# A change to a kernel

A Trainium2 kernel in raw Bass. Each change is traced through the code before it is run; then its result is given, and at the end why.

## The inputs

From the reference program:

~~~python
kernel_name = 'mk_conv_attn_hybrid_d2_conv_nchw256_r2_cb2fa0'
~~~

The reference program's inputs, by name, type and shape:

~~~text
x: float32 [8, 128, 32, 32]
L0_conv_wq: float32 [128, 128]
L0_conv_gq: float32 [128]
L0_conv_bq: float32 [128]
L0_conv_wkv: float32 [256, 128]
L0_conv_gkv: float32 [256]
L0_conv_bkv: float32 [256]
L0_conv_w_lepe: float32 [128, 1, 5, 5]
L0_conv_b_lepe: float32 [128]
L0_conv_w_fc1: float32 [512, 128]
L0_conv_g_fc1: float32 [512]
L0_conv_b_fc1: float32 [512]
L0_conv_w_dw: float32 [512, 1, 3, 3]
L0_conv_b_dw: float32 [512]
L0_conv_w_fc2: float32 [128, 512]
L0_conv_g_fc2: float32 [128]
L0_conv_b_fc2: float32 [128]
L1_attn_Wq: float32 [128, 128]
L1_attn_bq: float32 [128]
L1_attn_Wk: float32 [128, 128]
L1_attn_bk: float32 [128]
L1_attn_Wv: float32 [128, 128]
L1_attn_bv: float32 [128]
L1_attn_Wo: float32 [128, 128]
L1_attn_bo: float32 [128]
L1_ffn_router_w: float32 [8, 128]
L1_ffn_w1: float32 [8, 128, 128]
L1_ffn_b1: float32 [8, 128]
L1_ffn_w2: float32 [8, 128, 128]
L1_ffn_b2: float32 [8, 128]
~~~

## The kernel

This version passes the check below. Parts that the changes do not touch are left out, as marked.

~~~python
from contextlib import ExitStack
import concourse.bass as bass
from concourse import mybir
F32 = mybir.dt.float32
F32R = mybir.dt.float32r
U32 = mybir.dt.uint32
ALU = mybir.AluOpType
ACT = mybir.ActivationFunctionType
AX = mybir.AxisListType
IMAGES, C, SIDE = 8, 128, 32
TOK = SIDE * SIDE
HALF = TOK // 2
WIN_SIDE = SIDE // 2
WINS = WIN_SIDE * WIN_SIDE
WTILES = WINS // 128
PX = 4
SLOTS = 4
KEYS = SLOTS * PX
HEADS_A, CH_A = 8, 16
SCALE_A = float(C) ** -0.5
LSIDE = SIDE + 4
TAPS5 = 25
GROUPS = 4
# ... lines 24 to 27 left out
DIAGONALS = QUADS * 3
WEIGHT_DMAS = 2 + 4 * (3 + 1) + 4 * (1 + PAIRS)
HEADS_C, CH_C = 4, 32
TT = TOK // 128
UNITS = TT * HEADS_C
AHEAD = 3
P_BUFFERS = AHEAD
# ... lines 35 to 38 left out
EXPERTS = 8
# ... lines 40 to 47 left out
COLUMN = {}
_at = 0
for _name, _width in SECTIONS:
    COLUMN[_name] = (_at, _width)
    _at += _width
PACKED = _at
class Ring:
    def __init__(self, entries, slots):
        self.place, self.uses = {}, [0] * slots
        for i, name in enumerate(entries):
            s = i % slots
            self.place[name] = (s, self.uses[s])
            self.uses[s] += 1
    def slot(self, name):
        return self.place[name][0]
# ... lines 63 to 84 stand in the diff
        self.entries, self.early = entries, early
    def turn(self, name, n):
        s, k = self.place[name]
        on_slot = [other for other in self.early if self.place[other][0] == s]
        if name in self.early:
            if isinstance(n, int) and n == 0:
                return on_slot.index(name) + 1
            n = n - 1
        turn = n * self.uses[s] + k + 1 + len(on_slot)
        if isinstance(n, int) and n == IMAGES - 1:
            turn -= sum(self.entries.index(other) < self.entries.index(name) for other in on_slot)
        return turn
# ... lines 97 to 120 left out
        if e in (NEXT_IMAGE, NEXT_IMAGE + 1):
            order.append(("fc1", e - NEXT_IMAGE))
    return order
ORDER_B = main_order()
# ... lines 125 to 136 stand in the diff
        def sb(name, shape, dt=F32):
            return ctx.enter_context(nc.sbuf_tensor(name, shape, dt))
        def sem(name):
            return ctx.enter_context(nc.semaphore(name))
        W = sb("W", [128, PACKED])
        def w(name, a=0, b=None):
            at, width = COLUMN[name]
            return W[:, at + a:at + (width if b is None else b)]
        def col(name, i=0):
            return w(name, i, i + 1)
        X = sb("X", [128, TOK])
        Q = sb("Q", [128, WTILES, PX, C])
        KV = sb("KV", [128, WTILES, PX, 2 * C])
        V_PAD = sb("V_PAD", [128, LSIDE, LSIDE])
        KVSEL = sb("KVSEL", [128, WTILES, KEYS, 2 * C])
# ... lines 152 to 169 stand in the diff
        STACKED = sb("STACKED", [128, 2 * HEADS_C * TOK])
        QS = STACKED[:, 0:HEADS_C * TOK].rearrange("p (h n) -> p h n", h=HEADS_C)
        KS = STACKED[:, HEADS_C * TOK:2 * HEADS_C * TOK].rearrange("p (h n) -> p h n", h=HEADS_C)
        H1_PAD = sb("H1_PAD", [128, 2, MSIDE, MSIDE])
        STD = sb("STD", [128, 2, TT // 2])
        PT = sb("PT", [128, TURNED_BUFFERS, TT, 128])
        H2 = PT[:, 0:GROUPS].rearrange("p g t q -> p (g t q)").rearrange("p (a q n) -> p a q n", a=PAIRS, q=4)
        TN = sb("TN", [128, TOK])
        SQ = sb("SQ", [128, TOK])
        ATT = SQ
# ... lines 180 to 185 stand in the diff
        RT = TN[:, HALF + 2 * C:HALF + 3 * C]
        ACC = PT[:, GROUPS]
        spare = PT[:, GROUPS + 1].rearrange("p t q -> p (t q)")
        PROBS, BEST, BEST_AT, COMB, PICK = (
            spare[:, i * TT * EXPERTS:(i + k) * TT * EXPERTS] for i, k in ((0, 1), (1, 1), (2, 1), (3, 1), (4, 2)))
        PROBS, BEST, BEST_AT, COMB = (v.rearrange("p (t e) -> p t e", t=TT) for v in (PROBS, BEST, BEST_AT, COMB))
# ... lines 192 to 196 left out
        COMB_T = PT[0:EXPERTS, GROUPS - 1].rearrange("p t q -> p (t q)")
        psA = [ctx.enter_context(nc.psum_tensor(f"psA{i}", [128, HALF], F32)) for i in range(2)]
        psB = [ctx.enter_context(nc.psum_tensor(f"psB{i}", [128, 2 * HALF], F32)) for i in range(3)]
        weights_in = sem("weights_in")
        unpermuted = sem("unpermuted")
        ready = sem("ready")
        x_in, raster_in, out_done = sem("x_in"), sem("raster_in"), sem("out_done")
        a_ready = [sem(f"a_ready{i}") for i in range(2)]
        a_free = [sem(f"a_free{i}") for i in range(2)]
# ... lines 206 to 216 stand in the diff
        table_loaded = sem("table_loaded")
        high_ready, qk_ready, vt_ready = sem("high_ready"), sem("qk_ready"), sem("vt_ready")
        scaled_ready, p_ready = sem("scaled_ready"), sem("p_ready")
        rx_ready, att_ready = sem("rx_ready"), sem("att_ready")
        sum_ready, rsub_ready, rexp_ready = sem("sum_ready"), sem("rsub_ready"), sem("rexp_ready")
        comb_ready, combt_ready = sem("comb_ready"), sem("combt_ready")
        acc_ready, hg_ready, out_ready = sem("acc_ready"), sem("hg_ready"), sem("out_ready")
        fences = {e: sem(f"fence_{e}") for e in ("DVE", "Pool", "SP", "PE")}
        dve_a1, dve_a2, dve_b = sem("dve_a1"), sem("dve_a2"), sem("dve_b")
# ... lines 226 to 233 stand in the diff
        @block.sync
        def _(sp):
            def load_x(m):
                sp.dma_start(X[:], x_by_window[bass.ds(m, 1)].rearrange("a c n -> (a c) n")).then_inc(x_in, 16)
            def load_raster(m):
                if not (isinstance(m, int) and m == 0):
                    sp.wait_ge(x1_ready, m)
# ... lines 241 to 245 left out
            def store_table(m):
                sp.wait_ge(kv_ready, m + 1)
                fence(sp)
                for t in range(WTILES):
                    if not (isinstance(m, int) and m == 0):
                        sp.wait_ge(kvsel_in[t], 16 * SLOTS * m)
                sp.dma_start(table_rows, KV[:].rearrange("p t x c -> p t (x c)")).then_inc(table_in, 16)
# ... lines 253 to 259 stand in the diff
                store_out(n)
                if after is not None:
                    x_is_free(after)
                    load_x(after)
            sp.dma_start(W[:], packed).then_inc(weights_in, 16)
            sp.dma_start(PROD[:, 0:512], gains[:, 0:512]).then_inc(weights_in, 16)
            load_x(0)
            for q in range(4):
                rows = slice(32 * q, 32 * q + 32)
# ... lines 269 to 271 left out
                at = COLUMN["g_fc1"][0]
                sp.dma_start(FC1_COLS[rows], packed[:, at:at + 2 * GROUPS].rearrange("(c q) k -> q c k", q=4)[q]
                             ).then_inc(weights_in, 16)
            for block in range(4):
                rows = slice(32 * block, 32 * block + 32)
                at = COLUMN["b_dw"][0]
                sp.dma_start(DW_STAGE[rows], packed[:, at:at + GROUPS].rearrange("(q c) g -> c q g", q=4)
                             ).then_inc(weights_in, 16)
                at = COLUMN["fc2"][0]
                for pair in range(PAIRS):
                    g = 2 * pair + block % 2
                    sp.dma_start(FC2[rows, 4 * pair:4 * pair + 4], packed[:, at + C * g:at + C * g + C].rearrange(
                        "(q c) n -> c q n", q=4)).then_inc(weights_in, 16)
            load_raster(0)
# ... lines 286 to 301 stand in the diff
            def two_halves(ps, lhs, rhs, **kw):
                for h in range(2):
                    mm = pe.matmul(ps[:, h * HALF:(h + 1) * HALF], lhs, rhs[:, h * HALF:(h + 1) * HALF], **kw)
# ... lines 305 to 310 left out
            def a_project(m, t, p):
                if t == 0 and p == 0:
                    pe.wait_ge(x_in, 16 * (m + 1))
                ps, done = open_a(("qkv", t, p), m)
                at = p * WINS + t * 128
                pe.matmul(ps[:, 0:384], X[:, at:at + 128], w("wqkv"), **whole).then_inc(done, 1)
            def a_values(m, h):
                ps, done = open_a(("v", h), m)
                pe.matmul(ps[:], w("wqkv", 256, 384), X[:, h * HALF:(h + 1) * HALF], **whole).then_inc(done, 1)
            def a_windows(m):
                pe.wait_ge(xsum_ready, m + 1)
                ps, done = open_a("windows", m)
                pe.matmul(ps[:, 0:WINS], w("wqkv", 0, 128), X_SUM4, **whole)
                pe.matmul(ps[:, WINS:2 * WINS], w("wqkv", 128, 256), X_SUM4, **whole).then_inc(done, 1)
            def a_logits(m):
                pe.wait_ge(win_ready, 2 * (m + 1))
                ps, done = open_a("logits", m)
                for t in range(WTILES):
# ... lines 329 to 339 stand in the diff
                for t in range(WTILES):
                    for p in range(PX):
                        a_project(m, t, p)
# ... lines 343 to 444 left out
            def start_completed(n):
                s = RING_B.slot("start")
                pe.wait_ge(combt_ready, n + 1)
                for t in range(TT):
                    cols = slice(t * 128, (t + 1) * 128)
                    mm = pe.matmul(psB[s][:, cols], COMB_T[:, cols], w("b2")[0:EXPERTS], start=False,
                                   stop=t % (TT // 2) == TT // 2 - 1)
                mm.then_inc(b_ready[s], 1)
            def times_values(c, part, n):
                s = RING_A.slot(("pv", c))
                if part == 0:
# ... lines 456 to 458 left out
                    for u in range(last + 1 - AHEAD, last + 1) if c == TT - 1 else [last]:
                        slot = RING_B.slot(("turned", u))
                        pe.wait_ge(b_free[slot], RING_B.turn(("turned", u), n) + 1)
                    pe.wait_ge(a_free[s], RING_A.turn(("pv", c), n))
                for t in range(part * TT // HEADS_C, (part + 1) * TT // HEADS_C):
                    for h in range(HEADS_C):
                        rows = slice(CH_C * h, CH_C * (h + 1))
                        pe.matmul(psA[s][rows, 0:128], V[:, t, rows], PT[:, (HEADS_C * c + h) % TURNED_BUFFERS, t, :],
                                  start=t == 0, stop=t == TT - 1)
                if part == HEADS_C - 1:
                    pe.wait_ge(rx_ready, TT * n + c + 1)
                    for h in range(HEADS_C):
                        mm = pe.matmul(psA[s][CH_C * h:CH_C * (h + 1), 128:256], L[:, c, h:h + 1].broadcast_to([128, CH_C]),
                                       ident, **whole)
                    mm.then_inc(a_ready[s], 1)
            def behind(u, n):
                c, part = divmod(u, HEADS_C)
# ... lines 476 to 482 stand in the diff
                        emit(name, second)
                    if name[0] == "scores" and name[1] >= AHEAD:
                        behind(name[1] - AHEAD, n)
# ... lines 486 to 502 left out
                    if name == ("hidden", 1):
                        start_completed(n)
                        if first is not None:
                            for t, p in PROJECTIONS_AFTER["start completed"]:
                                a_project(first, t, p)
# ... lines 508 to 513 stand in the diff
                emit(name, 0)
            a_first_half(1)
            with pe.Fori(0, IMAGES - 2) as n:
                stages_b_to_d(n, n + 1, n + 2)
            stages_b_to_d(IMAGES - 2, IMAGES - 1, None)
            stages_b_to_d(IMAGES - 1, None, None)
# ... lines 520 to 527 stand in the diff
                    for wx in range(2):
                        act.activation(V_PAD[:, 2 + hy:2 + hy + SIDE:2, 2 + wx:2 + wx + SIDE:2],
                                       psA[s][:, wx * WINS:(wx + 1) * WINS].rearrange("c (j i) -> c j i", i=WIN_SIDE),
                                       ACT.Identity, bias=col("bv_a")).then_inc(v_ready, 1)
                    act.wait_ge(v_ready, PX * m + 2 * hy + 2)
                    act.sem_inc(a_free[s], 1)
            def a_windows(m):
                s = RING_A.slot("windows")
                act.wait_ge(a_ready[s], RING_A.turn("windows", m))
                for i, (out, bias) in enumerate(((QWIN, "bq_a"), (KWIN, "bk_a"))):
                    act.activation(out, psA[s][:, i * WINS:(i + 1) * WINS], ACT.Identity, bias=col(bias),
# ... lines 539 to 544 stand in the diff
            def evacuate(name, n, signal, *ops):
                s = RING_B.slot(name)
                act.wait_ge(b_ready[s], RING_B.turn(name, n))
# ... lines 548 to 552 left out
            def fc1(g, n):
                if g >= 2:
                    done = ("dw", 0, 1)
# ... lines 556 to 559 left out
            def dw(pair, x, n):
# ... lines 561 to 563 left out
            def centred(i, half, n):
                s = RING_B.slot(("centred", i, half))
                turn = RING_B.turn(("centred", i, half), n)
# ... lines 567 to 592 left out
            def stages_b_to_d(n, second, first):
# ... lines 594 to 601 left out
                load_table(ACT.Sqrt, 0, n)
                for half in range(2):
                    centred(0, half, n)
# ... lines 605 to 610 stand in the diff
                    for kind, stacked in (("q", QS), ("k", KS)):
                        if h == 3 and kind == "k":
                            turned(0, n)
                        s = RING_B.slot((kind, h))
                        act.wait_ge(b_ready[s], RING_B.turn((kind, h), n))
                        act.activation(stacked[0:96, h].bitcast(F32R), psB[s][0:96, :], ACT.Identity,
                                       bias=col(f"b{kind}_c", h)[0:96]).then_inc(high_ready, 1)
                exp(1, n)
                for u in range(1, UNITS):
# ... lines 620 to 627 stand in the diff
                deviation(1, 0, n)
                if first is not None:
                    a_windows(first)
# ... lines 631 to 644 left out
                for e in range(2, EXPERTS):
# ... lines 646 to 648 left out
                    if second is not None and e - 2 in (NEXT_IMAGE, NEXT_IMAGE + 1):
                        fc1(e - 2 - NEXT_IMAGE, second)
                load_table(ACT.Exp, 5, n)
            act.wait_ge(weights_in, 16 * WEIGHT_DMAS)
# ... lines 653 to 658 stand in the diff
            fc1(1, 0)
            a_windows(1)
            a_values(1)
# ... lines 662 to 666 left out
        def _(dve):
            class Chain:
                def __init__(self, counter, per_image):
                    self.counter, self.per_image = counter, per_image
                def at_image(self, n, done=0):
                    self.base, self.k = n * self.per_image, done
                def mark(self, ins):
                    self.k += 1
                    ins.then_inc(self.counter, 1)
                def settle(self):
                    if self.k:
                        dve.wait_ge(self.counter, self.base + self.k)
                def link(self, ins):
                    self.mark(ins)
                    self.settle()
# ... lines 682 to 688 stand in the diff
                chain = first_chain
# ... lines 690 to 701 stand in the diff
                    chain.mark(dve.tensor_tensor(Q[:, t, p, :], psA[s][:, 0:128], bias[:, 0:128], ALU.add))
                    chain.mark(dve.tensor_tensor(KV[:, t, p, :], psA[s][:, 128:384], bias[:, 128:384], ALU.add))
                    chain.settle()
                    dve.sem_inc(a_free[s], 1)
                    if t == WTILES - 1 and p == PX - 1:
                        dve.sem_inc(kv_ready, 1)
                        chain.check()
                def choose():
# ... lines 710 to 720 left out
                    dve.sem_inc(chosen_ready, 1)
                return [sums, choose] + [lambda t=t, p=p: rows(t, p) for t in range(WTILES) for p in range(PX)]
            def second_half(m):
                chain = second_chain(m)
                alone = isinstance(m, int) and m == 0
                def multiply_keys(t, q):
# ... lines 727 to 737 stand in the diff
                    q, half = divmod(i, 2)
                    keys = slice(half * KEYS // 2, (half + 1) * KEYS // 2)
# ... lines 740 to 794 stand in the diff
                for p in range(PX):
                    hy, wx = divmod(p, 2)
                    place = XLEPE[:].rearrange("c (j hy i wx) -> c hy j i wx", **dims)[:, hy, 8 * t:8 * t + 8, :, wx]
# ... lines 798 to 808 left out
            def stages_b_to_d(n, second, first):
                link = chain_b.link
                chain_b.at_image(n)
                steps = []
                if second is not None:
                    later_chain.at_image(second - 1)
                    steps = second_half(second)[EARLY_STEPS:]
                later = second_half(first)[:EARLY_STEPS] if first is not None else []
                front = first_half(first) if first is not None else []
                def run(queue, count):
                    for _ in range(min(count, len(queue))):
                        queue.pop(0)()
# ... lines 821 to 835 left out
                def normalise(i, half):
                    ps, free = arrived(("rstd", i, half))
                    dve.wait_ge(centred_ready, 2 * (2 * n + i) + half + 1)
                    link(dve.tensor_tensor(TN[:, columns(half)], TN[:, columns(half)], ps[:, 0:HALF], ALU.mult))
                    dve.sem_inc(free, 1)
                    dve.sem_inc(norm_ready, 1)
# ... lines 842 to 847 stand in the diff
                                             ALU.mult, ALU.max, NEGMAX[:, b, 0:1]).then_inc(free, 1)
                    negate_maximum(u)
                def negate_maximum(u):
                    s, b = RING_B.slot(("scores", u)), u % P_BUFFERS
                    dve.wait_ge(b_free[s], RING_B.turn(("scores", u), n) + 1)
                    dve.tensor_scalar(NEGMAX[:, b, 1:2], NEGMAX[:, b, 0:1], -1.0, None,
                                      ALU.mult).then_inc(scaled_ready, 1)
                def normaliser(c):
                    dve.wait_ge(p_ready, UNITS * n + HEADS_C * (c + 1))
                    dve.reciprocal(L[:, c, :], L[:, c, :]).then_inc(rx_ready, 1)
                def attended(c):
                    s = RING_A.slot(("pv", c))
                    dve.wait_ge(a_ready[s], RING_A.turn(("pv", c), n))
                    link(dve.tensor_copy(RT, psA[s][:, 128:256]))
# ... lines 862 to 868 stand in the diff
                    link(dve.scalar_tensor_tensor(out=x, in0=ps[:, columns(half)], scalar=col("b_fc2"), in1=x,
# ... lines 870 to 879 stand in the diff
                dve.sem_inc(free, 1)
                dve.sem_inc(vt_ready, 1)
                for h in range(HEADS_C):
                    for j, (kind, stacked, rows) in enumerate((("q", QS, slice(64, 96)), ("k", KS, slice(32, 64)))):
# ... lines 884 to 888 left out
                        dve.sem_inc(free, 1)
                        dve.sem_inc(qk_ready, 1)
                    if h > 0:
# ... lines 892 to 906 stand in the diff
                attended(TT - 2)
                attended(TT - 1)
                spread(1, 0)
# ... lines 910 to 920 left out
                logits = ps[:, 0:TT * EXPERTS].rearrange("p (t e) -> p t e", t=TT)
# ... lines 922 to 954 left out
                for e in range(EXPERTS):
                    ps, free = arrived(("expert", e))
                    for t in range(TT):
                        last = dve.scalar_tensor_tensor(out=ACC[:, t, :], in0=ps[:, t * 128:(t + 1) * 128],
                                                        scalar=COMB[:, t, e:e + 1], in1=ACC[:, t, :],
                                                        op0=ALU.mult, op1=ALU.add)
                    link(last)
                    dve.sem_inc(free, 1)
# ... lines 963 to 969 stand in the diff
            dve.tensor_tensor(w("wqkv"), w("wqkv"), PROD[:, 0:384], ALU.mult)
            gain = PROD[:, 384:512].unsqueeze(1).broadcast_to([128, PAIRS * 4, C])
            dve.tensor_tensor(FC2[:], FC2[:], gain, ALU.mult)
# ... lines 973 to 975 left out
            taps = PROD[:, 512:512 + GROUPS * TAPS3]
            for block in range(4):
                rows = slice(32 * block, 32 * block + 32)
                dve.tensor_copy(DW_COLS[rows], DW_STAGE[rows].rearrange("p q (a b) -> p b q a", b=2)[:, block % 2])
            for q in range(4):
                rows, shape = slice(32 * q, 32 * q + 32), [32, GROUPS * TAPS3, 32]
# ... lines 982 to 998 left out
        def _(pool):
            def gathers(m, t):
                if t == 0:
# ... lines 1002 to 1008 stand in the diff
                        KVSEL[:, t, PX * s:PX * (s + 1), :].rearrange("p x c -> p (x c)"), None, table,
                        bass.IndirectOffsetOnAxis(ap=CHOSEN[:, t, s:s + 1], axis=0)).then_inc(kvsel_in[t], 16)
            def key_product(m, t, i):
                if i == 0:
                    pool.wait_ge(kvsel_in[t], 16 * SLOTS * (m + 1))
                if t == 1 or i > 1:
                    pool.wait_ge(products_summed, products_before(m, t) + i - 1)
                q, half = divmod(i, 2)
                keys = slice(half * KEYS // 2, (half + 1) * KEYS // 2)
# ... lines 1018 to 1036 stand in the diff
                pool.sem_inc(a_free[s], 1)
            for s in range(3):
                pool.sem_inc(b_free[s], 1)
# ... lines 1040 to 1058 stand in the diff
def kernel(**inputs):
    import numpy as np
    import concourse.bacc as bacc
    from concourse.bass_utils import run_bass_kernel_spmd
# ... lines 1063 to 1070 left out
    def thrice(m):
        rows = m.shape[0]
# ... lines 1073 to 1075 left out
    dw = np.zeros((128, DIAGONALS), f32)
# ... lines 1077 to 1129 left out
~~~

## The check

Each version is built for the chip and then run in the instruction-level simulator with its race detector on. The run must end, and the outputs must be finite and agree with the reference within bounds. A version can fail by a data race, a semaphore race, a deadlock, NaN or inf, wrong values, a read of memory that it has not written, or a refusal by the build. The simulator fills memory that was never written with NaN and refuses most reads of bytes that still belong to an earlier tile. The race detector takes semaphore waits and drains, with what follows from them, as order. Queue order serves between TensorE's matmuls and transposes, except in the row-tile case below; on another engine it does not order a compute instruction's write after an earlier compute instruction's read, whatever the distance. It also counts as data races, when nothing orders them, two engines on one PSUM bank and 32-partition quadrant, reads included; two matmuls from different row tiles of one tiling mode into one bank and quadrant; and two Pool instructions in which different Q7 cores both read or both write the same 16 partitions, the cores being counted from each operand's start partition. A wait on an engine's compute instruction covers its earlier compute instructions. Most reads of SBUF or PSUM bytes last written under another tensor's name are refused, padding included.

## Change 1, to the kernel above

~~~diff
--- before.py
+++ after.py
@@ -63,22 +63,28 @@
     def turn(self, name, n):
         s, k = self.place[name]
         return n * self.uses[s] + k + 1
-class SharedRing(Ring):
-    def __init__(self, first, middle, second, slots):
-        super().__init__(first + middle + second, slots)
-        self.first, self.middle = first, middle
+class ImageRing:
+    def __init__(self, first, body, ahead, slots):
+        self.body, self.ahead = body, ahead
+        self.place = {name: i % slots for i, name in enumerate(body)}
+        self.first = first + [(name, ahead(name) - 1) for name in body if ahead(name) > 0]
+        self.emitted = self.first + [(name, n + ahead(name)) for n in range(IMAGES) for name in body
+                                     if n + ahead(name) < IMAGES]
+    def slot(self, name):
+        return self.place[name]
     def turn(self, name, m):
-        s, k = self.place[name]
-        if name in self.middle:
-            m = m + 1
-        turn = m * self.uses[s] + k + 1
-        if not (isinstance(m, int) and m == 0 and name in self.first):
-            turn = turn - sum(self.place[other][0] == s for other in self.middle)
-        if isinstance(m, int) and m == IMAGES:
-            turn -= sum(self.place[other][0] == s for other in self.first)
-        return turn
-RING_A = SharedRing(["windows", "logits"] + [("qkv", t, p) for t in range(WTILES) for p in range(PX)] + [("v", 0), ("v", 1)],
-                    [("pv", t) for t in range(TT)], [("attended", t) for t in range(WTILES)], 2)
+        s = self.place[name]
+        if isinstance(m, int):
+            before = self.emitted[:self.emitted.index((name, m)) + 1]
+            return sum(self.place[other] == s for other, _ in before)
+        on_slot = [other for other in self.body if self.place[other] == s]
+        first = sum(self.place[other] == s for other, _ in self.first)
+        return (m - self.ahead(name)) * len(on_slot) + first + on_slot.index(name) + 1
+ROUTED = ["windows", "logits"] + [("qkv", t, p) for t in range(WTILES) for p in range(PX)] + [("v", 0), ("v", 1)]
+LEPE = [("lepe", b) for b in range(2)]
+RING_A = ImageRing([(name, 0) for name in ROUTED],
+                   LEPE + [("pv", t) for t in range(TT)] + [("attended", t) for t in range(WTILES)] + ROUTED,
+                   lambda name: 2 if name in ROUTED else int(name in LEPE or name[0] == "attended"), 2)
 class EarlyRing(Ring):
     def __init__(self, entries, early, slots):
         super().__init__(entries, slots)
@@ -125,12 +131,15 @@
 RING_B = EarlyRing(ORDER_B, [("fc1", 0), ("fc1", 1)], 3)
 PROJECTIONS_AFTER = {"router": [(0, 0)], "combine": [(0, 1), (0, 2)], ("hidden", 1): [(0, 3), (1, 0)],
                      "start completed": [(1, 1), (1, 2)], ("expert", 0): [(1, 3)]}
+LEPE_PASSES = 2
+LEPE_GROUPS = [(a, tap) for a in range(LEPE_PASSES) for tap in range(TAPS5 + 1)]
+LEPE_BEFORE = {("dw", 0, 0): 12, ("dw", 1, 0): 8, "fc2": 10, ("centred", 0, 0): 6, ("var", 0, 0): 5, ("rstd", 0, 0): 6, "v": 5}
+LEPE_DMAS = 16
+VALUE_STEPS = 5 * PX
 LINKS_A1 = 20
-LINKS_A2 = 30
-EARLY_STEPS = 6
-MLP_STEPS = 20
-WINDOW_STEPS_AT = [3, 5, 8, 11, 14, 17, 19, 22, 25, 28]
-STEPS_TO_SOFTMAX = 26
+LINKS_A2 = 14
+EARLY_STEPS = 8
+LATE_STEPS = 2
 LINKS_B = 67 - 4 - TT
 def hybrid_layers(nc, x, x_by_window, packed, gains, out, table):
     with ExitStack() as ctx:
@@ -152,18 +161,21 @@
         PROD = sb("PROD", [128, KEYS * C])
         S = [sb("S", [128, PX, KEYS, HEADS_A])[:],
              KVSEL[:, 0, :, 0:PX * HEADS_A].rearrange("p k (q h) -> p q k h", q=PX)]
-        SUMS = sb("SUMS", [128, 2, PX * HEADS_A])
+        SUMS = sb("SUMS", [128, WTILES, 2, PX * HEADS_A])
         TOP = sb("TOP", [128, WTILES, 8])
         CHOSEN = sb("CHOSEN", [128, WTILES, 8], U32)
         XLEPE = sb("XLEPE", [128, TOK])
         X_SUM4, QWIN, KWIN = (PROD[:, i * WINS:(i + 1) * WINS] for i in range(3))
-        TAP = KV[:, 0].rearrange("p x c -> p (x c)")
         PRODUCTS = [KV[:, i].rearrange("p x c -> p (x c)") for i in range(2)]
+        IMAGE_0_PROD = KV[:].rearrange("p t x c -> p (t x c)")
         TAPS = PROD[:, 512:512 + GROUPS * TAPS3].rearrange("p (g dx dy) -> p g dx dy", g=GROUPS, dx=3)
         DW_STAGE = PROD[:, 576:576 + QUADS].rearrange("p (q g) -> p q g", q=4)
         FC1_STAGE = PROD[:, 1024:1024 + 128 * GROUPS].rearrange("p (g q c) -> p g q c", g=GROUPS, q=4)
         XR = sb("XR", [128, TOK])
         DIAG = sb("DIAG", [128, GROUPS * TAPS3, 32])
+        early_taps = COLUMN["fc2"][1] // 32
+        LEPE_DIAG = [w("fc2").rearrange("p (k c) -> p k c", c=32),
+                     sb("LEPE_DIAG", [128, TAPS5 - early_taps, 32])[:]]
         FC2 = sb("FC2", [128, PAIRS * 4, C])
         FC1_COLS = sb("FC1_COLS", [128, 2 * GROUPS])
         DW_COLS = sb("DW_COLS", [128, 4, PAIRS])
@@ -180,6 +192,7 @@
         V = sb("V", [128, TT, C])
         P = sb("P", [128, P_BUFFERS, TOK])
         HG = P
+        LEPE_OUT = P[:, 2]
         UNUSED = sb("UNUSED", [128, 1])
         NEGMAX = sb("NEGMAX", [128, P_BUFFERS, 2])
         L = sb("L", [128, TT, HEADS_C])
@@ -206,11 +219,12 @@
         b_ready = [sem(f"b_ready{i}") for i in range(3)]
         b_free = [sem(f"b_free{i}") for i in range(3)]
         xsum_ready, kv_ready, table_in = sem("xsum_ready"), sem("kv_ready"), sem("table_in")
-        v_ready, tap_ready, win_ready, chosen_ready = sem("v_ready"), sem("tap_ready"), sem("win_ready"), sem("chosen_ready")
+        v_ready, diag_ready, win_ready, chosen_ready = sem("v_ready"), sem("diag_ready"), sem("win_ready"), sem("chosen_ready")
         kvsel_in = [sem(f"kvsel_in{t}") for t in range(WTILES)]
         products_ready, products_summed = sem("products_ready"), sem("products_summed")
         s_ready, e_ready, attended_ready = sem("s_ready"), sem("e_ready"), sem("attended_ready")
-        pv_done, lepe_done, x1_ready = sem("pv_done"), sem("lepe_done"), sem("x1_ready")
+        pv_done, value_step, sums_ready = sem("pv_done"), sem("value_step"), sem("sums_ready")
+        lepe_copied, lepe_in, x1_ready = sem("lepe_copied"), sem("lepe_in"), sem("x1_ready")
         h1_ready, h2_ready, x2_ready = sem("h1_ready"), sem("h2_ready"), sem("x2_ready")
         centred_ready, square_ready, std_ready, rstd_ready, norm_ready = (
             sem("centred_ready"), sem("square_ready"), sem("std_ready"), sem("rstd_ready"), sem("norm_ready"))
@@ -226,8 +240,10 @@
         dve_a2_image_0 = sem("dve_a2_image_0")
         table_rows = table.rearrange("(t p) f -> p t f", p=128)
         ident = w("ident")
+        def pooled_before(m, t):
+            return 0 if isinstance(m, int) and m == 0 else WTILES * m - 1 + t
         def products_before(m, t):
-            return 2 * PX * (WTILES * (m - 1) + t)
+            return 2 * PX * pooled_before(m, t)
         def fence(engine):
             engine.sem_inc(fences[engine.engine.name], 1)
         block = ctx.enter_context(nc.Block())
@@ -253,7 +269,17 @@
             def store_out(n):
                 sp.wait_ge(out_ready, n + 1)
                 sp.dma_start(out[bass.ds(n, 1)].rearrange("a (t p) c -> p (a t) c", p=128), ACC).then_inc(out_done, 16)
-            def image_traffic(n, first, after):
+            def spread_lepe(m):
+                sp.wait_ge(lepe_copied, 2 * (m + 1))
+                for a in range(LEPE_PASSES):
+                    for b in range(2):
+                        r, at = 2 * a + b, HALF * b + 256 * a
+                        for c in range(4):
+                            sp.dma_start(XLEPE[32 * r:32 * r + 32, 256 * c:256 * c + 256],
+                                         LEPE_OUT[32 * c:32 * c + 32, at:at + 256]).then_inc(lepe_in, 16)
+            def image_traffic(n, second, first, after):
+                if second is not None:
+                    spread_lepe(second)
                 if first is not None:
                     load_raster(first)
                     store_table(first)
@@ -286,16 +312,17 @@
             store_table(0)
             x_is_free(1)
             load_x(1)
+            spread_lepe(0)
             load_raster(1)
             store_table(1)
             x_is_free(2)
             load_x(2)
             with sp.Fori(0, IMAGES - 3) as n:
-                image_traffic(n, n + 2, n + 3)
+                image_traffic(n, n + 1, n + 2, n + 3)
                 fence(sp)
-            image_traffic(IMAGES - 3, IMAGES - 1, None)
-            image_traffic(IMAGES - 2, None, None)
-            image_traffic(IMAGES - 1, None, None)
+            image_traffic(IMAGES - 3, IMAGES - 2, IMAGES - 1, None)
+            image_traffic(IMAGES - 2, IMAGES - 1, None, None)
+            image_traffic(IMAGES - 1, None, None, None)
             sp.wait_ge(out_done, 16 * (IMAGES + 1))
         @block.tensor
         def _(pe):
@@ -329,11 +356,37 @@
                     mm = pe.matmul(ps[:, t * WINS:(t + 1) * WINS], QWIN[:, t * 128:(t + 1) * 128], KWIN, **whole)
                 mm.then_inc(done, 1)
             def a_attended(m, t):
-                pe.wait_ge(attended_ready, WTILES * m + t + 1)
+                image_0 = isinstance(m, int) and m == 0
+                pe.wait_ge(attended_ready, WTILES if image_0 else WTILES * m + t + 1)
                 ps, done = open_a(("attended", t), m)
                 for p in range(PX):
                     mm = pe.transpose(ps[:, p * 128:(p + 1) * 128], Q[:, t, p, :], ident)
                 mm.then_inc(done, 1)
+            def lepe_taps(m, groups):
+                for a, tap in groups:
+                    if (a, tap) == LEPE_GROUPS[0]:
+                        pe.wait_ge(diag_ready, 8)
+                        pe.wait_ge(v_ready, PX * (m + 1))
+                        for b in range(2):
+                            pe.wait_ge(a_free[b], RING_A.turn(("lepe", b), m))
+                        fence(pe)
+                    if (a, tap) == (0, TAPS5):
+                        pe.wait_ge(raster_in, 16 * (m + 1))
+                        fence(pe)
+                    dy, dx = divmod(tap, 5)
+                    for c in range(4):
+                        for b in range(2):
+                            rows = slice(64 * a + 32 * b, 64 * a + 32 * b + 32)
+                            if tap < TAPS5:
+                                late, k = divmod(tap, early_taps)
+                                weights = LEPE_DIAG[late][rows, k, :]
+                                values = V_PAD[rows, 8 * c + dy:8 * c + dy + 8, dx:dx + SIDE]
+                            else:
+                                weights, values = ident[rows, rows], XLEPE[rows, 256 * c:256 * c + 256]
+                            mm = pe.matmul(psA[b][32 * c:32 * c + 32, 256 * a:256 * a + 256], weights, values,
+                                           start=tap == 0, stop=tap == TAPS5)
+                            if (a, tap) == LEPE_GROUPS[-1] and c == 3:
+                                mm.then_inc(a_ready[b], 1)
             def a_first_half(m):
                 a_windows(m)
                 a_logits(m)
@@ -476,7 +529,12 @@
                 if c > 0:
                     times_values(c - 1, part, n)
             def stages_b_to_d(n, second, first):
+                groups = list(LEPE_GROUPS)
                 for name in ORDER_B:
+                    if second is not None:
+                        count = LEPE_BEFORE.get(name, 0)
+                        lepe_taps(second, groups[:count])
+                        groups = groups[count:]
                     if name not in RING_B.early:
                         emit(name, n)
                     elif second is not None:
@@ -508,6 +566,7 @@
             pe.wait_ge(weights_in, 16 * WEIGHT_DMAS)
             pe.wait_ge(ready, 3)
             a_first_half(0)
+            lepe_taps(0, LEPE_GROUPS)
             for t in range(WTILES):
                 a_attended(0, t)
             for name in RING_B.early:
@@ -520,8 +579,6 @@
         @block.scalar
         def _(act):
             def a_values(m):
-                if not (isinstance(m, int) and m == 0):
-                    act.wait_ge(lepe_done, TAPS5 * m)
                 for hy in range(2):
                     s = RING_A.slot(("v", hy))
                     act.wait_ge(a_ready[s], RING_A.turn(("v", hy), m))
@@ -539,6 +596,14 @@
                                    scale=1.0 / PX).then_inc(win_ready, 1)
                 act.wait_ge(win_ready, 2 * (m + 1))
                 act.sem_inc(a_free[s], 1)
+            def lepe_copy(m):
+                if not (isinstance(m, int) and m == 0):
+                    act.wait_ge(lepe_in, 16 * LEPE_DMAS * m)
+                for b in range(2):
+                    act.wait_ge(a_ready[b], RING_A.turn(("lepe", b), m))
+                    act.activation(LEPE_OUT[:, HALF * b:HALF * b + HALF], psA[b][:], ACT.Copy).then_inc(lepe_copied, 1)
+                    act.wait_ge(lepe_copied, 2 * m + b + 1)
+                    act.sem_inc(a_free[b], 1)
             def a_exp(t, m):
                 act.wait_ge(s_ready, WTILES * m + t + 1)
                 act.activation(S[t], S[t], ACT.Exp, scale=SCALE_A).then_inc(e_ready, 1)
@@ -605,6 +670,9 @@
                 for half in range(2):
                     deviation(0, half, n)
                 load_table(ACT.Exp, 1, n)
+                if second is not None:
+                    lepe_copy(second)
+                    a_exp(1, second)
                 for h in range(HEADS_C):
                     if h == 3:
                         exp(0, n)
@@ -620,8 +688,6 @@
                     if u + 1 < UNITS:
                         exp(u + 1, n)
                     turned(u, n)
-                    if second is not None and u == WINDOW_STEPS_AT[STEPS_TO_SOFTMAX - EARLY_STEPS - MLP_STEPS] - 1:
-                        a_exp(1, second)
                     if u == PROJECTED + 3:
                         centred(1, 0, n)
                 load_table(ACT.Sqrt, 2, n)
@@ -653,6 +719,7 @@
             act.wait_ge(ready, 3)
             a_windows(0)
             a_values(0)
+            lepe_copy(0)
             a_exp(0, 0)
             a_exp(1, 0)
             fc1(0, 0)
@@ -682,7 +749,7 @@
                 def check(self):
                     assert self.k == self.per_image, (self.counter, self.k)
             first_chain, chain_b = Chain(dve_a1, LINKS_A1), Chain(dve_b, LINKS_B)
-            image_0_chain, later_chain = Chain(dve_a2_image_0, LINKS_A2 + 2 * WTILES * PX), Chain(dve_a2, LINKS_A2)
+            image_0_chain, later_chain = Chain(dve_a2_image_0, LINKS_A2 + 4 * PX), Chain(dve_a2, LINKS_A2)
             def second_chain(m):
                 return image_0_chain if isinstance(m, int) and m == 0 else later_chain
             def first_half(m):
@@ -690,12 +757,13 @@
                 def sums():
                     chain.at_image(m)
                     dve.wait_ge(x_in, 16 * (m + 1))
+                    if not (isinstance(m, int) and m == 0):
+                        dve.wait_ge(attended_ready, WTILES * m)
                     dve.tensor_reduce(X_SUM4, X[:].rearrange("c (p w) -> c w p", p=PX), AX.X,
                                       ALU.add).then_inc(xsum_ready, 1)
                 def rows(t, p):
                     if t == 0 and p == 0 and not (isinstance(m, int) and m == 0):
                         dve.wait_ge(table_in, 16 * m)
-                        dve.wait_ge(lepe_done, TAPS5 * m)
                     s = RING_A.slot(("qkv", t, p))
                     dve.wait_ge(a_ready[s], RING_A.turn(("qkv", t, p), m))
                     bias = w("qkv_bias")
@@ -727,11 +795,11 @@
                     if q == 0:
                         dve.wait_ge(kvsel_in[t], 16 * SLOTS * (m + 1))
                     chain.settle()
-                    chain.mark(dve.tensor_tensor(PROD[:].rearrange("p (k c) -> p k c", k=KEYS), KVSEL[:, t, :, 0:C],
+                    chain.mark(dve.tensor_tensor(IMAGE_0_PROD.rearrange("p (k c) -> p k c", k=KEYS), KVSEL[:, t, :, 0:C],
                                                  Q[:, t, q, :].unsqueeze(1).broadcast_to([128, KEYS, C]), ALU.mult))
                 def sum_channels(t, q):
                     chain.settle()
-                    chain.mark(dve.tensor_reduce(S[t][:, q], PROD[:].rearrange("p (k h c) -> p k h c", k=KEYS, c=CH_A),
+                    chain.mark(dve.tensor_reduce(S[t][:, q], IMAGE_0_PROD.rearrange("p (k h c) -> p k h c", k=KEYS, c=CH_A),
                                                  AX.X, ALU.add))
                 def sum_products(t, i):
                     dve.wait_ge(products_ready, products_before(m, t) + i + 1)
@@ -740,55 +808,52 @@
                     dve.tensor_reduce(S[t][:, q, keys, :], PRODUCTS[i % 2].rearrange("p (k h c) -> p k h c", h=HEADS_A, c=CH_A),
                                       AX.X, ALU.add).then_inc(products_summed, 1)
                 def less_maximum(t):
-                    top, by_head = SUMS[:, 0, :], S[t].rearrange("p q k h -> p q h k")
+                    top, by_head = SUMS[:, t, 0, :], S[t].rearrange("p q k h -> p q h k")
                     chain.settle()
-                    if not alone:
+                    if not (alone and t == 1):
                         dve.wait_ge(products_summed, products_before(m, t) + 2 * PX)
-                        if t == 1:
-                            dve.wait_ge(kvsel_in[t], 16 * SLOTS * (m + 1))
+                    if not alone and t == 1:
+                        dve.wait_ge(kvsel_in[t], 16 * SLOTS * (m + 1))
                     chain.link(dve.tensor_reduce(top.rearrange("p (q h) -> p q h", q=PX), by_head, AX.X, ALU.max))
                     dve.tensor_tensor(S[t], S[t], top.rearrange("p (q h) -> p q h", q=PX).unsqueeze(2)
                                       .broadcast_to([128, PX, KEYS, HEADS_A]), ALU.subtract).then_inc(s_ready, 1)
                 def sum_keys(t):
                     dve.wait_ge(e_ready, WTILES * m + t + 1)
-                    chain.link(dve.tensor_reduce(SUMS[:, 0, :].rearrange("p (q h) -> p q h", q=PX),
+                    chain.link(dve.tensor_reduce(SUMS[:, t, 0, :].rearrange("p (q h) -> p q h", q=PX),
                                                  S[t].rearrange("p q k h -> p q h k"), AX.X, ALU.add))
-                    chain.mark(dve.reciprocal(SUMS[:, 1, :], SUMS[:, 0, :]))
+                    chain.link(dve.reciprocal(SUMS[:, t, 1, :], SUMS[:, t, 0, :]))
+                    dve.sem_inc(sums_ready, 1)
                 def multiply_values(t, q):
-                    if not alone and q == 0:
-                        dve.wait_ge(kvsel_in[t], 16 * SLOTS * (m + 1))
                     chain.settle()
-                    chain.mark(dve.tensor_tensor(PROD[:].rearrange("p (k h c) -> p k h c", k=KEYS, h=HEADS_A),
+                    chain.mark(dve.tensor_tensor(IMAGE_0_PROD.rearrange("p (k h c) -> p k h c", k=KEYS, h=HEADS_A),
                                                  KVSEL[:, t, :, C:2 * C].rearrange("p k (h c) -> p k h c", h=HEADS_A),
                                                  S[t][:, q].unsqueeze(3).broadcast_to([128, KEYS, HEADS_A, CH_A]),
                                                  ALU.mult))
                 def attend(t, q):
                     chain.settle()
-                    chain.mark(dve.tensor_reduce(Q[:, t, q, :], PROD[:].rearrange("p (k f) -> p f k", k=KEYS),
+                    chain.mark(dve.tensor_reduce(Q[:, t, q, :], IMAGE_0_PROD.rearrange("p (k f) -> p f k", k=KEYS),
                                                  AX.X, ALU.add))
                     if q == PX - 1:
                         chain.settle()
                         dve.sem_inc(pv_done, 1)
                         heads = Q[:, t].rearrange("p q (h c) -> p (q h) c", h=HEADS_A)
-                        dve.tensor_tensor(heads, heads, SUMS[:, 1, :].unsqueeze(2)
+                        dve.tensor_tensor(heads, heads, SUMS[:, t, 1, :].unsqueeze(2)
                                           .broadcast_to([128, PX * HEADS_A, CH_A]), ALU.mult).then_inc(attended_ready, 1)
                 def key_steps(t):
-                    if not alone:
+                    if not (alone and t == 1):
                         return [lambda t=t, i=i: sum_products(t, i) for i in range(2 * PX)]
                     return [step for q in range(PX)
                             for step in (lambda t=t, q=q: multiply_keys(t, q), lambda t=t, q=q: sum_channels(t, q))]
-                def softmax_steps(t):
-                    return [lambda: less_maximum(t), lambda: sum_keys(t)]
                 def value_steps(t):
                     return [step for q in range(PX)
                             for step in (lambda t=t, q=q: multiply_values(t, q), lambda t=t, q=q: attend(t, q))]
-                if alone:
-                    return [step for t in range(WTILES) for step in key_steps(t) + softmax_steps(t) + value_steps(t)]
-                woven = [step for pair in zip(value_steps(0), key_steps(1)) for step in pair]
-                return key_steps(0) + softmax_steps(0) + woven + softmax_steps(1) + value_steps(1)
+                second_keys = key_steps(1)
+                steps = key_steps(0) + [lambda: less_maximum(0)] + second_keys[:4] + [lambda: sum_keys(0)]
+                steps += second_keys[4:] + [lambda: less_maximum(1), lambda: sum_keys(1)]
+                return steps + (value_steps(1) if alone else [])
             def window_residual(m, t):
                 if t == 0:
-                    dve.wait_ge(lepe_done, TAPS5 * (m + 1))
+                    dve.wait_ge(lepe_in, 16 * LEPE_DMAS * (m + 1))
                 dims = dict(j=WIN_SIDE, hy=2, i=WIN_SIDE, wx=2)
                 s = RING_A.slot(("attended", t))
                 dve.wait_ge(a_ready[s], RING_A.turn(("attended", t), m))
@@ -842,6 +907,8 @@
                 def scale_scores(u):
                     ps, free = arrived(("scores", u))
                     b = u % P_BUFFERS
+                    if u == 2 and second is not None:
+                        dve.wait_ge(lepe_in, 16 * LEPE_DMAS * (second + 1))
                     at = TOK - 128 - 128 * (u // HEADS_C)
                     fence(dve)
                     dve.tensor_tensor_reduce(P[:, b, :], ps[:], w("band", at, at + TOK), 1.0, -3.0e38,
@@ -862,7 +929,7 @@
                     link(dve.tensor_tensor(ATT[:, 128 * c:128 * (c + 1)], psA[s][:, 0:128], RT, ALU.mult))
                     dve.sem_inc(a_free[s], 1)
                     dve.sem_inc(att_ready, 1)
-                run(steps, MLP_STEPS)
+                run(steps, len(steps) - LATE_STEPS)
                 ps, free = arrived("fc2")
                 for half in range(2):
                     x = XR[:, columns(half)]
@@ -870,10 +937,12 @@
                                                   op0=ALU.add, op1=ALU.add))
                     dve.sem_inc(x2_ready, 1)
                 dve.sem_inc(free, 1)
+                run(steps, 1)
                 for half in range(2):
                     spread(0, half)
                 for half in range(2):
                     normalise(0, half)
+                run(steps, 1)
                 ps, free = arrived("v")
                 link(dve.tensor_tensor(V[:], ps[:].rearrange("p (t c) -> p t c", t=TT),
                                        w("bv_row").unsqueeze(1).broadcast_to([128, TT, C]), ALU.add))
@@ -892,15 +961,12 @@
                         scale_scores(h - 1)
                 for u in range(HEADS_C - 1, UNITS):
                     scale_scores(u)
-                    if u in WINDOW_STEPS_AT:
-                        run(steps, 1)
                     if u % HEADS_C == 2 and u >= HEADS_C:
                         normaliser(u // HEADS_C - 1)
                     if u % HEADS_C == HEADS_C - 1 and u >= 2 * HEADS_C:
                         attended(u // HEADS_C - 2)
                     if u == PROJECTED + 3:
                         residual_add("wo", 0, col("bo_c"))
-                run(steps, 16)
                 normaliser(TT - 1)
                 assert not steps
                 run(front, 1)
@@ -963,7 +1029,7 @@
                     if e == 0 and second is not None:
                         to_stream(second)
                     run(front, {0: 1}.get(e, 0))
-                    run(later, {4: 1, 5: 1, 6: 2, 7: 2}.get(e, 0))
+                    run(later, {5: 1, 6: 1, 7: EARLY_STEPS - 2}.get(e, 0))
                 dve.sem_inc(out_ready, 1)
                 chain_b.check()
             dve.wait_ge(weights_in, 16 * WEIGHT_DMAS)
@@ -1002,7 +1068,7 @@
                     pool.wait_ge(chosen_ready, m + 1)
                     pool.wait_ge(table_in, 16 * (m + 1))
                     if not (isinstance(m, int) and m == 0):
-                        pool.wait_ge(pv_done, WTILES * m)
+                        pool.wait_ge(pv_done, 1)
                     fence(pool)
                 for s in range(SLOTS):
                     pool.indirect_dma_start(
@@ -1018,19 +1084,27 @@
                 pool.tensor_tensor(PRODUCTS[i % 2].rearrange("p (k c) -> p k c", c=C), KVSEL[:, t, keys, 0:C],
                                    Q[:, t, q, :].unsqueeze(1).broadcast_to([128, KEYS // 2, C]), ALU.mult
                                    ).then_inc(products_ready, 1)
-            def taps(m):
-                pool.wait_ge(raster_in, 16 * (m + 1))
-                pool.wait_ge(v_ready, PX * (m + 1))
-                acc = XLEPE[:].rearrange("c (y x) -> c y x", y=SIDE)
-                product = TAP.rearrange("c (y x) -> c y x", y=SIDE)
-                for tap in range(TAPS5):
-                    dy, dx = divmod(tap, 5)
+            def values(m, t):
+                done = VALUE_STEPS * pooled_before(m, t)
+                pool.wait_ge(e_ready, WTILES * m + t + 1)
+                for q in range(PX):
                     fence(pool)
-                    pool.tensor_scalar(product, V_PAD[:, dy:dy + SIDE, dx:dx + SIDE], col("lepe_w", tap), 0.0,
-                                       ALU.mult, ALU.add).then_inc(tap_ready, 1)
-                    pool.wait_ge(tap_ready, TAPS5 * m + tap + 1)
-                    pool.tensor_tensor(acc, acc, product, ALU.add).then_inc(lepe_done, 1)
-                    pool.wait_ge(lepe_done, TAPS5 * m + tap + 1)
+                    pool.tensor_tensor(PROD[:].rearrange("p (k h c) -> p k h c", k=KEYS, h=HEADS_A),
+                                       KVSEL[:, t, :, C:2 * C].rearrange("p k (h c) -> p k h c", h=HEADS_A),
+                                       S[t][:, q].unsqueeze(3).broadcast_to([128, KEYS, HEADS_A, CH_A]),
+                                       ALU.mult).then_inc(value_step, 1)
+                    done = done + 1
+                    pool.wait_ge(value_step, done)
+                    for keys in (8, 4, 2, 1):
+                        into = PROD[:, 0:keys * C] if keys > 1 else Q[:, t, q, :]
+                        pool.tensor_tensor(into, PROD[:, 0:keys * C], PROD[:, keys * C:2 * keys * C], ALU.add
+                                           ).then_inc(value_step, 1)
+                        done = done + 1
+                        pool.wait_ge(value_step, done)
+                pool.wait_ge(sums_ready, WTILES * m + t + 1)
+                heads = Q[:, t].rearrange("p q (h c) -> p (q h) c", h=HEADS_A)
+                pool.tensor_tensor(heads, heads, SUMS[:, t, 1, :].unsqueeze(2).broadcast_to([128, PX * HEADS_A, CH_A]),
+                                   ALU.mult).then_inc(attended_ready, 1)
             pool.memset(V_PAD[:], 0.0).then_inc(ready, 1)
             pool.memset(H1_PAD[:], 0.0).then_inc(ready, 1)
             for s in range(2):
@@ -1040,19 +1114,28 @@
             pool.sem_inc(out_done, 16)
             pool.sem_inc(table_loaded, 1)
             pool.wait_ge(weights_in, 16 * WEIGHT_DMAS)
+            pool.wait_ge(ready, 3)
+            for q in range(4):
+                rows = slice(32 * q, 32 * q + 32)
+                for late, taps in enumerate((slice(0, early_taps), slice(early_taps, TAPS5))):
+                    shape = [32, taps.stop - taps.start, 32]
+                    pool.tensor_tensor(LEPE_DIAG[late][rows], ident[rows, rows].unsqueeze(1).broadcast_to(shape),
+                                       w("lepe_w")[rows, taps].unsqueeze(2).broadcast_to(shape), ALU.mult
+                                       ).then_inc(diag_ready, 1)
+                    pool.wait_ge(diag_ready, 2 * q + late + 1)
             def window_stage(m):
-                gathers(m, 0)
-                for i in range(2 * PX):
-                    if i == 2:
-                        gathers(m, 1)
-                    key_product(m, 0, i)
-                for i in range(2 * PX):
-                    key_product(m, 1, i)
-                pool.wait_ge(products_summed, products_before(m, WTILES))
-                taps(m)
+                for t in range(WTILES):
+                    gathers(m, t)
+                for t in range(WTILES):
+                    for i in range(2 * PX):
+                        key_product(m, t, i)
+                for t in range(WTILES):
+                    values(m, t)
             for t in range(WTILES):
                 gathers(0, t)
-            taps(0)
+            for i in range(2 * PX):
+                key_product(0, 0, i)
+            values(0, 0)
             window_stage(1)
             with pool.Fori(0, IMAGES - 2) as n:
                 window_stage(n + 2)
~~~

### Trace

1. The hunks in order.
 - `ImageRing` replaces `SharedRing`: turns on psA[0] and psA[1], with new "lepe" entries.
 - New constants: `LEPE_GROUPS`, `LEPE_BEFORE`, `LINKS_A2` 14, `EARLY_STEPS` 8, `LATE_STEPS` 2.
 - SBUF: SUMS doubled, `IMAGE_0_PROD` over KV, `LEPE_DIAG` over `w("fc2")` plus a new tensor, `LEPE_OUT` over `P[:, 2]`.
 - Semaphores: diag_ready, value_step, sums_ready, lepe_copied and lepe_in arrive; tap_ready and lepe_done go.
 - SP: `spread_lepe`. PE: `lepe_taps` into psA[0] and psA[1]. ACT: `lepe_copy`, and `a_exp(1, second)` moved.
 - DVE: image 0 and later steps rearranged.
 - Pool: taps removed, diagonals and `values` added.

2. Ring turns. Is an image counted twice? `body` is lepe 0, 1, pv 0..7, attended 0, 1, then 12 routed entries: 24 names, 12 per slot. `first` holds the 12 routed for image 0, then lepe and attended at 0 and routed at 1, so 12 + 4 + 12 = 28 entries, 14 per slot. For lepe 0 at symbolic m = n + 1 the turn is (m - 1) * 12 + 14 + 1. At n = 0 the explicit count gives 14 in `first` plus itself, 15. They agree. In the tail the integer branch counts the emitted list itself. This closes.

3. Chain counts. Later images: `less_maximum` links once and `sum_keys` twice, for two tiles, 6. The old 30 was 6 + 16 value steps + 8 elsewhere, so 6 + 8 = 14. Image 0 adds 8 key links and 8 value links for t = 1, which is `4 * PX` = 16. Both agree.

4. Step counts. The second half has 8 + 1 + 4 + 1 + 4 + 2 = 20 steps. `later` runs 1 + 1 + 6 = 8 and 12 remain; `len(steps) - LATE_STEPS` = 10, then 1 and 1. `assert not steps` holds. `LEPE_BEFORE` sums to 12 + 8 + 10 + 6 + 5 + 6 + 5 = 52 = 2 * 26, so every group is emitted.

5. Pool products. `pooled_before(0, 0)` = 0, (1, 0) = 1, (1, 1) = 2, (2, 0) = 3. Products by then are 0, 8, 16, 24, which matches one pooled tile for image 0 and two for each later one. Image 0's t = 1 multiply writes over both PRODUCTS; DVE has passed `less_maximum(0)`, which waits for products_summed 8. This closes.

6. Pool values. Per q there is one multiply and four adds, five increments, and `VALUE_STEPS` = 20 per tile. Each is waited on before the next. The add into `PROD[:, 0:keys * C]` reads the same first range elementwise and a disjoint second one. The last add writes Q, which key_product read earlier on Pool with completions covered by Pool's `value_step` waits. SUMS is covered by sums_ready. PROD against X_SUM4, QWIN and KWIN: `sums` now waits `attended_ready` at 2m. Can Pool's image 1 increment stand in for DVE's image 0 one? Pool must first pass `chosen_ready` 2, produced later on DVE. Closed.

7. S[1] lies in KVSEL[:, 0], columns 0:32. Could gathers(m, 0) overwrite it while `sum_keys(1)` reads it? `values(m - 1, 1)` waits `sums_ready` 2m before the next stage's gather, so that read is complete. For image 1, `pv_done` 1 covers DVE's image 0 reads. Closed.

8. Lepe data path. The output at partitions 32c, columns 256a, bank b holds channels 64a + 32b and rows 8c to 8c + 7. `spread_lepe` takes `LEPE_OUT[32c.., 512b + 256a]` into `XLEPE[32(2a + b).., 256c..]`. The layout agrees. The DMAs number 2 * 2 * 4 = 16 = `LEPE_DMAS`. DVE and `lepe_copy` wait for 256 per image. XLEPE is overwritten only after lepe_copied, which follows a_ready and so the identity matmuls.

9. Diagonals. `early_taps` is the fc2 width over 32. FC2 itself is filled from `packed`, and Pool writes W's fc2 columns after all weights arrive. Four q times two halves give diag_ready 8, and PE waits for 8. Starts of `ident[rows, rows]`, `w("lepe_w")[rows]` and the output all lie at 32q, the same cores. Closed on the printed lines; any other reader of `w("fc2")` would be in the left-out ones.

10. PE tiles in `lepe_taps`. `rows = slice(64 * a + 32 * b, ...)` sets the row tile and `psA[b][32 * c:32 * c + 32, ...]` the column tile and bank. Pass a = 0: bank 0 from row tile 0, bank 1 from row tile 32. Within one tap the two row tiles go to different banks, and across taps each bank keeps its row tile. So no conflict inside a pass.

11. The `start=tap == 0` of pass 1 clears bits over the whole bank and quadrant, pass 0's columns included. Does pass 0 lose a sum? Its group ended at tap 25, and only bits are cleared, not data. Closed for values.

12. Is the boundary between the passes ordered? Last of pass 0, tap 25: c = 0, b = 0 writes psA[0] quadrant 0, columns 0:256, from row tile 0. Eight matmuls later, pass 1 tap 0: c = 0, b = 0 writes psA[0] quadrant 0, columns 256:512, from row tile 64. Both contract over 32 rows into 32 columns, so the tiling mode is the same. Each psA is 512 fp32, one bank, so disjoint columns do not separate them.

13. What stands between them? Waits occur at `(a, tap) == LEPE_GROUPS[0]` and at `(0, TAPS5)`, both before the tap 25 matmuls. At (1, 0) neither condition holds. Only `LEPE_GROUPS[-1]` with c = 3 increments anything, so nothing signals completion of pass 0. For image 0 `lepe_taps(0, LEPE_GROUPS)` runs straight across. For later images the cuts are 12, 20 and 30, and the boundary at 26 lies inside the "fc2" chunk, so no other instruction intervenes.

14. Does queue order serve? The Trainium skill's PSUM page says two TensorE writes from different row tiles of one tiling mode into one bank and quadrant raise the collision, that PSUM is to be guarded by bank and quadrant, not by address, and that software must synchronise them. The TensorE page puts starts of different tiles about 4 ns apart: eight later is some 32 ns, while a 256-column matmul streams for over 100 ns. They overlap in fact, and the check excludes queue order across row tiles of one tiling mode in one bank and quadrant. The same holds for every c and b.

15. Deadlock before that point? For image 0 PE needs diag_ready (Pool setup), v_ready (`a_values(0)`), a_free from the v evacuations, and raster 0, loaded at setup. None depends on lepe. In steady state `sum_keys(1)` waits for `a_exp(1)`, after `lepe_copy`, whose last groups stand before "v" and need only rstd and DVE's earlier work. No cycle appears in the printed lines.

16. Weighing: counters, rings, data layout and Pool hand-offs close. The unsignalled change of row tile on one bank and quadrant occurs on every schedule and already at image 0. The forecast is a data race in PSUM at the step from group (0, 25) to (1, 0).

Verdict before the run: it fails with a data race (chance of passing: 10 in 100).

### Result

The version failed with a data race.

~~~text
PsumBankConflict: PSUM bank conflict (core 0): PE WRITE(psA0) and the earlier PE WRITE(psA0) both use PSUM bank 0, partitions 0-31, and nothing orders them: the earlier instruction is PE instruction #215 and engine PE is only synchronized with PE instructions through #14. PSUM collision: two Tensor Engine matmuls from different row tiles (stationary operands at SBUF partitions 0 and 64, tiling mode 32x32) write the same PSUM bank quadrant (partitions 0-31 and 0-31) without ordering. The PE array runs different row tiles of one tiling mode concurrently; on trn2 this is NRT error 1004 (PSUM_COLLISION) at 4 or more fp32 columns per matmul and silently wrong sums at 1-2 columns.
Prior Instruction I-471 :  PE Matmult out=[dt.float32@psA0_set:[[512, 32], [1, 256]]] in=[dt.float32@XLEPE_set:[[1024, 32], [1, 256]], dt.float32@W_set+5187:[[7429, 32], [1, 32]]] start_tensor_calc=False stop_tensor_calc=True tile_size=(32, 32) tile_position=(0, 0) 
Current Instruction I-479 :  PE Matmult out=[dt.float32@psA0_set+256:[[512, 32], [1, 256]]] in=[dt.float32@V_PAD_set+82944:[[1296, 32], [36, 8], [1, 32]], dt.float32@W_set+476736:[[7429, 32], [1, 32]]] start_tensor_calc=True stop_tensor_calc=False tile_size=(32, 32) tile_position=(64, 0) 
  F
~~~

## Trying a fix

Steps 12 to 14 found this. I-471, position (0, 0), is tap 25 of pass 0; I-479, position (64, 0), is tap 0 of pass 1, both on psA0, partitions 0-31. One repair is a completion count from pass 0's last matmul, awaited at (1, 0).

~~~diff
--- before.py
+++ after.py
@@ -225,4 +225,5 @@
         s_ready, e_ready, attended_ready = sem("s_ready"), sem("e_ready"), sem("attended_ready")
         pv_done, value_step, sums_ready = sem("pv_done"), sem("value_step"), sem("sums_ready")
+        lepe_pass = sem("lepe_pass")
         lepe_copied, lepe_in, x1_ready = sem("lepe_copied"), sem("lepe_in"), sem("x1_ready")
         h1_ready, h2_ready, x2_ready = sem("h1_ready"), sem("h2_ready"), sem("x2_ready")
@@ -371,4 +372,7 @@
                             pe.wait_ge(a_free[b], RING_A.turn(("lepe", b), m))
                         fence(pe)
+                    if (a, tap) == (1, 0):
+                        pe.wait_ge(lepe_pass, m + 1)
+                        fence(pe)
                     if (a, tap) == (0, TAPS5):
                         pe.wait_ge(raster_in, 16 * (m + 1))
@@ -388,4 +392,6 @@
                             if (a, tap) == LEPE_GROUPS[-1] and c == 3:
                                 mm.then_inc(a_ready[b], 1)
+                            if (a, tap) == (0, TAPS5) and c == 3 and b == 1:
+                                mm.then_inc(lepe_pass, 1)
             def a_first_half(m):
                 a_windows(m)
~~~

The last matmul of pass 0 increments `lepe_pass` once per image, and its completion covers the earlier PE matmuls in both banks. The wait for m + 1 then orders pass 1. The next increment follows that wait on PE, so it brings no semaphore race or deadlock. One more semaphore and one more fence per image should fit. The remaining risk is a second fault that the early stop hid, in the Pool values, the aliases of P and W, or left-out lines. Chance of passing: 71 in 100.

The patched version passed the check.

The run confirms that the completion count and its wait close the collision under the check; no chip ran it. The patch cures the fault: `lepe_pass` is incremented by a matmul, not by the sequencer. It gives up the overlap of pass 0's last matmuls with pass 1's first ones, and keeps the rest of the change. The wait and the added `fence(pe)` were run together, so the fence is not shown to be needed.

## Why change 1 failed

The check's text decides the case: queue order between TensorE's matmuls does not serve across row tiles of one tiling mode that write one bank and quadrant. The Trainium skill's PSUM page has the same rule, from AWS's tiling guide. Before the change Pool computed the taps into XLEPE, and the printed psA matmuls contracted over all 128 partitions, so no change of row tile met on a psA bank. A chip would be exposed too: the page gives error 1004 at this width.

The trace in hindsight. The forecast of the trace was right, and steps 12 and 13 decided it.

Step 13's "Only `LEPE_GROUPS[-1]` with c = 3 increments anything" is false: `fence(pe)` also increments, twice before the boundary, though it signals no matmul's completion. Step 14's "They overlap in fact" is an estimate that no run timed.

Step 13's placing of the cut in the "fc2" chunk assumes the order of the left-out `ORDER_B`; image 0 does not need it. Step 3's "8 elsewhere" and step 9 also rest partly on left-out lines.

The patched version leaves rings, chain counts, Pool hand-offs and step 15's waits unchanged, and its pass settles those doubts for the simulator.

To carry over. When a change splits TensorE work into passes whose operands start at different partitions, compare tiling mode, row tile, bank and quadrant across each pass boundary, and where only the row tile differs look for an explicit drain or a wait that follows from a completion increment of the earlier pass's matmuls, directly or through another engine, even where the columns are disjoint.
